# A change to a kernel

A Trainium2 kernel in raw Bass. Each change is traced through the code before it is run; then its result is given, and at the end why.

## The inputs

From the reference program:

~~~python
kernel_name = 'mk_gnn_preln_d2_gnn_r8_3a7a0c'
~~~

The reference program's inputs, by name, type and shape:

~~~text
x: float32 [6250, 512]
src: int32 [100000]
dst: int32 [100000]
edge_attr_4: float32 [100000, 4]
edge_attr_8: float32 [100000, 8]
L0_gnn_W_self: float32 [512, 512]
L0_gnn_b_self: float32 [512]
L0_gnn_W_neigh: float32 [512, 512]
L0_gnn_gamma: float32 [512]
L0_gnn_beta: float32 [512]
L0_gnn_alpha: float32 []
L1_gnn_W_up0: float32 [128, 128]
L1_gnn_W_up1: float32 [128, 128]
L1_gnn_W_mlp1: float32 [8, 64]
L1_gnn_W_mlp2: float32 [64, 64]
L1_gnn_W_mlp3: float32 [64, 64]
L1_gnn_W_mlp4: float32 [64, 512]
L1_gnn_W_out0: float32 [256, 128]
L1_gnn_W_out1: float32 [256, 128]
~~~

## The kernel

This version passes the check below. Parts that the changes do not touch are left out, as marked.

~~~python
import math
from contextlib import ExitStack
import numpy as np
import concourse.bass as bass
from concourse import mybir
F32 = mybir.dt.float32
F32R = mybir.dt.float32r
I32 = mybir.dt.int32
ALU = mybir.AluOpType
ACT = mybir.ActivationFunctionType
AX = mybir.AxisListType
P = 128
N_NODES, D = 6250, 512
N_EDGES = 100000
KC = D // P
NT = -(-N_NODES // P)
NP = NT * P
WINDOW_ROWS = NP + P
TJ = 4
GE = TJ * P
NG = -(-N_EDGES // GE)
MUL = 128
# ... lines 23 to 28 left out
AW = D + 1
NW = NG // 2
B_SLOTS, B_LAG = 4, 4
D_SLOTS, D_LAG = 4, 7
# ... lines 33 to 36 left out
GP = NG // 2
def gnn_kernel(nc, x, src_g, dst_rows, dst_cols, attr_cols, feat_g, w_self, w_neigh, b_self, gamma, beta,
               alpha, w_up0, w_up1, w_mlp1, w_mlp2, w_mlp3, w_mlp4, w_out0, w_out1, out):
    table0 = nc.dram_tensor("table0", (NP, D), F32, kind="Internal").ap()
    table1 = nc.dram_tensor("table1", (NP, D), F32, kind="Internal").ap()
    resid = nc.dram_tensor("resid", (NP, D), F32, kind="Internal").ap()
    acc0 = nc.dram_tensor("acc0", (WINDOW_ROWS, AW), F32, kind="Internal").ap()
    meta = nc.dram_tensor("meta", (2, NG), I32, kind="Internal").ap()
    with ExitStack() as ctx:
        def sb(name, shape, dt=F32):
            return ctx.enter_context(nc.sbuf_tensor(name, shape, dt))
        def sem(name):
            return ctx.enter_context(nc.semaphore(name))
        def carve(arena, sizes):
            views, at = [], 0
            for shape in sizes:
                n = math.prod(shape)
                v = arena[:, at:at + n]
                if len(shape) == 2:
                    v = v.rearrange("p (a b) -> p a b", a=shape[0])
                if len(shape) == 3:
                    v = v.rearrange("p (a b c) -> p a b c", a=shape[0], b=shape[1])
                views.append(v)
                at += n
            assert at <= arena.shape[1], (at, arena.shape)
            return views
        big = sb("big", [P, NT * D])
        sel = sb("sel", [P, 4, TJ * P], F32R)
# ... lines 65 to 71 stand in the diff
        eps_t = sb("eps_t", [P, 1])
        ident = sb("ident", [P, P])
        iota_n = sb("iota_n", [P, P])
        window_start = sb("window_start", [P, NT])
        rel = sb("rel", [P, NG * TJ])
# ... lines 77 to 83 stand in the diff
        rstd = sb("rstd", [P, 2, 1])
        shift = sb("shift", [P, 2, 1])
        stats2 = sb("stats2", [P, 2, 6])
        mean_var2 = sb("mean_var2", [P, 2, 2])
        std2 = sb("std2", [P, 2, 1])
        rstd2 = sb("rstd2", [P, 2, 1])
        shift2 = sb("shift2", [P, 2, 1])
# ... lines 91 to 105 stand in the diff
                  (1, HALF), (1, HALF), (2, HALF), (1, 8 * MUL), (1, 8 * MUL), (2, 4 * MUL),
                  (1, NG * TJ * 4), (1, P), (1, P), (1, P), (1, D), (4, MUL)])
        prod = prod_u[:, :, 0:8 * MUL]
        def u_of(b):
# ... lines 110 to 129 stand in the diff
        s_meta_out = sem("s_meta_out")
        s_meta_in = sem("s_meta_in")
        s_setup = sem("s_setup_chain")
        s_zero = sem("s_zero_rows")
        s_zeroed = sem("s_zero_tile")
        ENGINES = 5
        def barrier(eng, n):
            eng.drain().then_inc(s_bar, 1)
            eng.wait_ge(s_bar, ENGINES * n)
        def hold(eng):
            eng.sem_inc(s_held, 1)
        class Chain:
            def __init__(self, eng, s, base=0):
                self.eng, self.s, self.base, self.n = eng, s, base, 0
            def link(self, ins):
# ... lines 145 to 152 stand in the diff
        a_std = sem("a_std")
        a_shift = sem("a_shift")
        a_h = sem("a_h_ready")
        a_T = sem("a_h_transposed")
        a_Tc = sem("a_h_transposed_copied")
        a_mm = sem("a_products")
# ... lines 159 to 167 stand in the diff
                self.idx_in = [sem(f"{name}_idx_in{s}") for s in range(slots)]
# ... lines 169 to 171 left out
                self.lo = sem(f"{name}_lo")
# ... lines 173 to 179 left out
        bx = EdgeSemsB("bx", 1)
# ... lines 181 to 198 stand in the diff
                self.bufs = min(2, slots)
# ... lines 200 to 222 left out
        dx = EdgeSemsD("dx", 1)
# ... lines 224 to 232 stand in the diff
                        with eng.Fori(0, n_more) as w:
# ... lines 234 to 236 left out
        block = ctx.enter_context(nc.Block())
# ... lines 238 to 267 stand in the diff
                sp.dma_start(src_idx[s][:, :], src_g[bass.ds(g, 1), :, :].rearrange("a p j -> (a p) j")
# ... lines 269 to 272 left out
                    idx_b(bm, k, i, s, k)
# ... lines 274 to 288 stand in the diff
            sp.dma_start(w2_sb[:, 0, :], w_mlp2).then_inc(s_dw, 16)
# ... lines 290 to 306 left out
        def _(pool):
            nc.gpsimd.memset(ident[:, :], 0.0).then_inc(s_pool_const, 1)
            nc.gpsimd.memset(ones[:, :].bitcast(F32), 1.0)
            nc.gpsimd.memset(eps_t[:, :], LN_EPS)
            nc.gpsimd.iota(iota_n[:, :], pattern=[[1, P]], base=0, channel_multiplier=0,
# ... lines 312 to 341 stand in the diff
                pool.wait_ge(rows_free, (k + 1) * per_step)
                hold(pool)
            def gather_tile(x_, table, s, j):
                nc.gpsimd.indirect_dma_start(
                    rows[s][:, j * D:(j + 1) * D], None, table,
                    bass.IndirectOffsetOnAxis(ap=src_idx[s][:, j:j + 1], axis=0)).then_inc(x_.rows_in[s], 16)
# ... lines 348 to 374 left out
            def step_b(i, s):
                k = i * B_SLOTS + s
                known = isinstance(k, int)
                if s % 2 == 0 and not (known and k < B_LAG):
                    add_window(bm, acc0, stage_b, k - B_LAG, s // 2, i * 2 + s // 2 - B_LAG // 2,
                               first=known and k == B_LAG)
# ... lines 381 to 388 left out
            def general_b(x_, g, w, k):
                gather_waits(x_, k, 0, k, x_.summed, 1)
                for j in range(TJ):
                    gather_tile(x_, table0, 0, j)
# ... lines 393 to 437 stand in the diff
            pool.sem_inc(dm.lo_p, RING)
# ... lines 439 to 472 left out
            general_pass(pool, dx, general_d)
# ... lines 474 to 504 stand in the diff
            def b_hi(x_, i, s, k):
# ... lines 506 to 516 left out
            def b_round(i, last=False):
                for s in range(B_SLOTS):
                    k = i * B_SLOTS + s
                    if s == 1:
                        act.wait_ge(b_kept, i + 1)
                        nc.scalar.activation(hT_b[:, 0, :], big[:, bass.ds(i * D, D)], ACT.Copy).then_inc(b_hT, 1)
# ... lines 523 to 533 left out
            def general_b(x_, g, w, k):
                b_hi(x_, k, 0, k)
# ... lines 536 to 584 stand in the diff
            act.sem_inc(dm.sum_copied, 1)
# ... lines 586 to 591 left out
            def silu(x_, n, k, s):
                act.wait_ge(x_.layer[n], k + 1)
                to = (h1[:, 0, :], h2[:, 0, :], h3[:, s, :])[n]
                nc.scalar.activation(to, psum[:, 0, 0:HALF], ACT.Silu, scale=scales[n]).then_inc(x_.act[n], 1)
            def copy_sum(x_, k, w):
                act.wait_ge(x_.tile, k * TJ + TJ + RING)
                act.wait_ge(x_.T, w + 1)
                nc.scalar.activation(sum_sb[:, 0, :], flat[:, 3 * D:5 * D], ACT.Copy).then_inc(x_.sum_copied, 1)
# ... lines 600 to 622 left out
                def has(step):
                    return known is None or 0 <= known + step < NG
# ... lines 625 to 664 left out
            general_pass(act, dx, general_d)
# ... lines 666 to 690 stand in the diff
                                               ALU.subtract))
            full, part = divmod(N_EDGES, P)
# ... lines 693 to 728 stand in the diff
                                        iota_n[:, :].unsqueeze(1).to_broadcast([P, TJ, P]),
# ... lines 730 to 738 left out
            def b_lo(x_, s, k):
                for j in range(TJ):
                    dve.wait_ge(x_.hi, k * TJ + j + 1)
                    b = (s % x_.bufs) * TJ + j
                    nc.vector.tensor_tensor(lo_b[:, b, :], rows[s][:, j * D:(j + 1) * D],
                                            hi_b[:, b, :].bitcast(F32), ALU.subtract).then_inc(x_.lo, 1)
            dve.sem_inc(b_kept, 1)
            with dve.Fori(0, NT) as i:
                for s in range(B_SLOTS):
# ... lines 748 to 751 left out
                    if s == 2:
                        dve.wait_ge(b_self_mm, i + 1)
                        nc.vector.tensor_tensor(self_part[:, bass.ds(i * D, D)], psum[:, 4, :], bias_bc[:, :],
                                                ALU.add).then_inc(b_kept, 1)
            barrier(dve, 2)
            def general_b(x_, g, w, k):
                dve.wait_ge(x_.summed, k + 1)
                select(x_, rel_of_window(x_, g, w, k), 0)
# ... lines 760 to 818 stand in the diff
            nc.vector.tensor_scalar(w4_sb[:, 0, 0:3 * MUL], w4_sb[:, 0, 0:3 * MUL], silu_scale, None, ALU.mult)
            nc.vector.tensor_scalar(w4_sb[:, 0, 3 * MUL:], w4_sb[:, 0, 3 * MUL:], silu_scale / math.sqrt(3.0),
                                    None, ALU.mult)
            nc.vector.tensor_scalar(wout_sb[:, :, :], wout_sb[:, :, :], (2 * MUL) ** -0.5 / AVG_NEIGHBORS,
                                    None, ALU.mult).then_inc(s_dw_scaled, 1)
# ... lines 824 to 826 left out
            def products(x_, g, s, k, j):
# ... lines 828 to 830 left out
                s0, s1 = row[:, 0:MUL], row[:, MUL:]
# ... lines 832 to 885 left out
# ... lines 886 to 909 stand in the diff
            def b_step(x_, s, k, bank, w, parts, first=True, last=True):
# ... lines 911 to 913 left out
                for j in range(TJ):
                    sel_j = sel[:, s, j * P:(j + 1) * P]
                    pe.wait_ge(x_.lo, k * TJ + j + 1)
# ... lines 917 to 922 left out
            def self_product(i):
                pe.wait_ge(b_hT, i + 1)
                for c in range(KC):
                    last = nc.tensor.matmul(psum[:, 4, :], hT_b[:, 0, c * P:(c + 1) * P], ws_sb[:, c, :],
                                            start=(c == 0), stop=(c == KC - 1))
                last.then_inc(b_self_mm, 1)
# ... lines 929 to 933 left out
# ... lines 934 to 957 stand in the diff
# ... lines 958 to 962 left out
            def mlp(x_, n, i, s, k):
# ... lines 964 to 970 left out
                nc.tensor.matmul(psum[:, 0, 0:HALF], w, h, start=True, stop=True).then_inc(x_.layer[n], 1)
# ... lines 972 to 1013 left out
                def has(step):
                    return known is None or 0 <= known + step < NG
# ... lines 1016 to 1095 left out
~~~

## The check

Each version is built for the chip and then run in the instruction-level simulator with its race detector on. The run must end, and the outputs must be finite and agree with the reference within bounds. A version can fail by a data race, a semaphore race, a deadlock, NaN or inf, wrong values, a read of memory that it has not written, or a refusal by the build. The simulator fills memory that was never written with NaN and refuses most reads of bytes that still belong to an earlier tile.

## Change 1, to the kernel above

~~~diff
--- before.py
+++ after.py
@@ -65,7 +65,7 @@
         hi = sb("hi", [P, RING, 8 * MUL], F32R)
         lo = sb("lo", [P, RING, 8 * MUL], F32R)
         ones = sb("ones", [P, 2], F32R)
-        work = sb("work", [P, 2 * KC * D + 10 * D])
+        work = sb("work", [P, KC * D + D + 2 * AW + 2 * TJ * D])
         self_part = big
         bias_bc, gamma_bc, beta_bc = sb("bias_bc", [P, D]), sb("gamma_bc", [P, D]), sb("beta_bc", [P, D])
         alpha_bc = sb("alpha_bc", [P, 1])
@@ -77,7 +77,8 @@
         rel_w = sb("rel_w", [P, TJ])
         src_idx = [sb(f"src_idx{s}", [P, TJ], I32) for s in range(B_SLOTS)]
         meta_row = sb("meta_row", [1, 4 * NG], I32)
-        START, MORE, BEFORE = 0, NG, 2 * NG
+        START, MORE, BEFORE, TOTAL = 0, NG, 2 * NG, 3 * NG
+        FIRST, SPAN = 3 * NG + 1, 3 * NG + 2
         stats = sb("stats", [P, 2, 6])
         mean_var = sb("mean_var", [P, 2, 2])
         std = sb("std", [P, 2, 1])
@@ -91,15 +92,19 @@
         deg = sb("deg", [P, 2, 1])
         rdeg = sb("rdeg", [P, 2, 1])
         w_up = sb("w_up", [P, 2, MUL])
-        ws_sb, wn_sb, xt, ht, h_t, hn_t, res_t = carve(
-            work, [(KC, D), (KC, D), (2, D), (2, D), (2, D), (2, D), (2, D)])
+        ws_sb, wn_sb, xt, ht, h_t = carve(work, [(KC, D), (KC, D), (2, D), (2, D), (2, D)])
         _, hT_b, stage_b, rows_in_work = carve(work, [(KC, D), (1, D), (2, AW), (2, TJ * D)])
         rows_alone = sb("rows_alone", [P, B_SLOTS - 2, TJ * D])
+        hn_t, res_t, dst_r, dst_c, start_c = carve(
+            rows_alone[:, :, :].rearrange("p a b -> p (a b)"), [(2, D), (2, D), (2 * GE,), (NG * TJ,), (NG,)])
+        dst_r_i, dst_c_i, start_bc = dst_r[0:GP, :].bitcast(I32), dst_c.bitcast(I32), start_c.bitcast(I32)
+        up_t = rows_alone[:, 0, 0:2 * D].rearrange("p (a b) -> p a b", a=2)
+        zero = lo[:, 0, 0:AW].bitcast(F32)
         rows = [rows_alone[:, 0, :], rows_alone[:, 1, :], rows_in_work[:, 0, :], rows_in_work[:, 1, :]]
         hi_b = hi[:, :, :].rearrange("p a (b n) -> p (a b) n", b=2)
         lo_b = lo[:, :, :].rearrange("p a (b n) -> p (a b) n", b=2)
-        acc_t, res_c, h0_t, y_t, neg_t, x2_t, h2_t, h2T_t, up_t = carve(
-            work, [(2, AW), (2, D), (2, D), (2, D), (1, D), (2, D), (2, D), (1, D), (2, D)])
+        acc_t, res_c, h0_t, y_t, neg_t, x2_t, h2_t, h2T_t = carve(
+            work, [(2, AW), (2, D), (2, D), (2, D), (1, D), (2, D), (2, D), (1, D)])
         (prod_u, q_t, feat_t, h1, h2, h3, sum_sb, sumT_sb, o_sb, attr, w1_sb, w2_sb, w3_sb, w4_sb,
          wout_sb) = carve(
             big, [(RING, 9 * MUL), (RING, 3 * MUL), (D_SLOTS, HALF),
@@ -110,20 +115,22 @@
             return prod_u[:, b, 8 * MUL:]
         def p1_u(b):
             return prod_u[:, b, :].rearrange("p (c v) -> p c v", v=MUL)[:, 0::8, :]
-        _, dst_r, dst_c, start_c = carve(big, [(AW,), (2 * GE,), (NG * TJ,), (NG,)])
-        dst_r_i, dst_c_i, start_bc = dst_r[0:GP, :].bitcast(I32), dst_c.bitcast(I32), start_c.bitcast(I32)
-        least_g, most_g = sb("least_g", [GP, 2], I32), sb("most_g", [GP, 2], I32)
+        least_g = sb("least_g", [GP, 2], I32)
         least = sb("least", [GP, 2], I32)
         more = sb("more", [GP, 2], I32)
         more_f = sb("more_f", [1, NG])
         zero_f = sb("zero_f", [1, NG])
         prefix_f = sb("prefix_f", [1, NG])
+        from_start, from_end = sb("from_start", [1, NG]), sb("from_end", [1, NG])
+        bound_f = sb("bound_f", [1, 2])
         psum = ctx.enter_context(nc.psum_tensor("psum", [P, 8, D], F32))
         flat = psum[:, :, :].rearrange("p b n -> p (b n)")
         s_bar = sem("s_barrier")
         s_held = sem("s_waits_held")
+        s_wn = sem("s_w_neigh_in")
         s_w = sem("s_weights_in")
-        s_dst = sem("s_dst_in")
+        s_dst = sem("s_dst_rows_in")
+        s_dst_cols = sem("s_dst_columns_in")
         s_const = sem("s_constants_made")
         s_pool_const = sem("s_pool_constants")
         s_meta_made = sem("s_meta_made")
@@ -145,8 +152,17 @@
                 self.n += 1
                 ins.then_inc(self.s, 1)
                 self.eng.wait_ge(self.s, self.base + self.n)
-        def pair(r, s):
-            return r * 2 + s
+        def rounds(eng, step, last):
+            peel = 5
+            for n in range(peel):
+                step(n, n % 2, n // 2)
+            with eng.Fori(peel // 2, NT // 2) as r:
+                step(2 * r + 1, 1, r)
+                step(2 * r + 2, 0, r + 1)
+            for n in range(NT, last):
+                step(n, n % 2, n // 2)
+        def has(n, back=0, least=0):
+            return not isinstance(n, int) or (0 <= n - back < NT and n >= least)
         a_x_in = [sem(f"a_x_in{s}") for s in range(2)]
         a_chain = sem("a_vector_chain")
         a_var = sem("a_variance")
@@ -159,9 +175,8 @@
         a_hn = sem("a_neigh_copied")
         a_kept = sem("a_transposed_kept")
         a_res = sem("a_resid_made")
-        a_res_out = sem("a_resid_out")
-        a_hn_out = sem("a_table_out")
-        a_out_free = sem("a_stored")
+        a_res_out = [sem(f"a_resid_out{s}") for s in range(2)]
+        a_hn_out = [sem(f"a_table_out{s}") for s in range(2)]
         class EdgeSemsB:
             def __init__(self, name, slots):
                 self.slots = slots
@@ -181,18 +196,17 @@
         b_hT = sem("b_hT_taken")
         b_self_mm = sem("b_self_product")
         b_kept = sem("b_self_kept")
-        c_in = [sem(f"c_in{s}") for s in range(2)]
-        c_chain = sem("c_vector_chain")
+        c_acc_in = [sem(f"c_acc_in{s}") for s in range(2)]
+        c_res_in = [sem(f"c_resid_in{s}") for s in range(2)]
+        c_chain_in, c_chain_out = sem("c_vector_chain_in"), sem("c_vector_chain_out")
         c_var, c_std, c_shift, c_y = sem("c_var"), sem("c_std"), sem("c_shift"), sem("c_y")
+        c_affine = sem("c_affine")
         c_var2, c_std2, c_shift2 = sem("c_var2"), sem("c_std2"), sem("c_shift2")
-        c_x2 = sem("c_x2_made")
-        c_h2 = sem("c_h2_made")
+        c_x2, c_h2 = sem("c_x2_made"), sem("c_h2_made")
         c_T, c_Tc, c_up = sem("c_h2_transposed"), sem("c_h2_transposed_copied"), sem("c_up_products")
         c_upc = sem("c_up_copied")
-        c_affine = sem("c_affine")
-        c_x2_out, c_up_out = sem("c_x2_out"), sem("c_table_out")
-        c_x2_free = sem("c_x2_stored")
-        c_up_free = sem("c_up_stored")
+        c_x2_out = [sem(f"c_x2_out{s}") for s in range(2)]
+        c_up_out = [sem(f"c_table_out{s}") for s in range(2)]
         class EdgeSemsD:
             def __init__(self, name, slots):
                 self.slots = slots
@@ -224,9 +238,12 @@
         s_dw = sem("d_weights_in")
         s_dw_scaled = sem("d_weights_scaled")
         def general_pass(eng, x, step):
-            any_more = eng.value_load(meta_row[0:1, 3 * NG:3 * NG + 1], min_val=0, max_val=NG * NT)
+            any_more = eng.value_load(meta_row[0:1, TOTAL:TOTAL + 1], min_val=0, max_val=NG * NT)
             with eng.If(any_more > 0):
-                with eng.Fori(0, NG) as g:
+                first = eng.value_load(meta_row[0:1, FIRST:FIRST + 1], min_val=0, max_val=NG - 1)
+                span = eng.value_load(meta_row[0:1, SPAN:SPAN + 1], min_val=1, max_val=NG)
+                with eng.Fori(0, span) as n:
+                    g = nc.s_assert_within(first + n, 0, NG - 1)
                     n_more = eng.value_load(meta_row[0:1, bass.ds(g + MORE, 1)], min_val=0, max_val=NT - 1)
                     before = eng.value_load(meta_row[0:1, bass.ds(g + BEFORE, 1)], min_val=0, max_val=NG * NT)
                     with eng.If(n_more > 0):
@@ -238,30 +255,41 @@
         @block.sync
         def _(sp):
             sp.dma_start(dst_r_i[:, :], dst_rows).then_inc(s_dst, 16)
-            sp.dma_start(dst_c_i[:, :], dst_cols).then_inc(s_dst, 16)
-            sp.dma_start(wn_sb, w_neigh.rearrange("(c p) n -> p c n", p=P)).then_inc(s_w, 16)
-            sp.dma_start(ws_sb, w_self.rearrange("(c p) n -> p c n", p=P)).then_inc(s_w, 16)
-            sp.dma_start(bias_bc[:, :], b_self).then_inc(s_w, 16)
-            sp.dma_start(gamma_bc[:, :], gamma).then_inc(s_w, 16)
-            sp.dma_start(beta_bc[:, :], beta).then_inc(s_w, 16)
-            sp.dma_start(alpha_bc[:, :], alpha).then_inc(s_w, 16)
-            sp.dma_start(w_up[:, 0, :], w_up0).then_inc(s_w, 16)
-            sp.dma_start(w_up[:, 1, :], w_up1).then_inc(s_w, 16)
-            def load_x(i, s):
-                t = pair(i, s)
-                sp.wait_ge(a_res, t + 1)
-                sp.dma_start(xt[:, s, :], x[bass.ds(t * P, P), :]).then_inc(a_x_in[s], 16)
-            sp.wait_ge(s_meta_made, 1)
-            sp.dma_start(meta[0, :].rearrange("(p c) -> p c", c=2), least[:, :]).then_inc(s_meta_out, 16)
-            sp.dma_start(meta[1, :].rearrange("(p c) -> p c", c=2), more[:, :]).then_inc(s_meta_out, 16)
-            sp.wait_ge(s_meta_out, 32)
-            sp.dma_start(meta_row[0:1, 0:2 * NG], meta.rearrange("(a r) g -> a (r g)", a=1)).then_inc(s_meta_in, 16)
-            sp.dma_start(start_bc[:, :], meta[0, :].partition_broadcast(P)).then_inc(s_meta_in, 16)
-            with sp.Fori(0, NT // 2) as i:
-                for s in range(2):
-                    load_x(i, s)
-            load_x(NT // 2, 0)
-            sp.wait_ge(s_zeroed, 1)
+            def move_a(n, s, r):
+                if has(n, 2):
+                    sp.wait_ge(a_res, n - 1)
+                if has(n):
+                    sp.dma_start(xt[:, s, :], x[bass.ds(n * P, P), :]).then_inc(a_x_in[s], 16)
+                if has(n, 2):
+                    sp.dma_start(resid[bass.ds((n - 2) * P, P), :], res_t[:, s, :]).then_inc(a_res_out[s], 16)
+                if has(n, 4):
+                    sp.wait_ge(a_hn, n - 3)
+                    sp.dma_start(table0[bass.ds((n - 4) * P, P), :], hn_t[:, s, :]).then_inc(a_hn_out[s], 16)
+                if isinstance(n, int) and n == 1:
+                    sp.dma_start(wn_sb, w_neigh.rearrange("(c p) n -> p c n", p=P)).then_inc(s_wn, 16)
+                    sp.dma_start(dst_c_i[:, :], dst_cols).then_inc(s_dst_cols, 16)
+                    load_rest()
+            def load_rest():
+                sp.wait_ge(s_meta_made, 1)
+                sp.dma_start(meta[0, :].rearrange("(p c) -> p c", c=2), least[:, :]).then_inc(s_meta_out, 16)
+                sp.dma_start(meta[1, :].rearrange("(p c) -> p c", c=2), more[:, :]).then_inc(s_meta_out, 16)
+                sp.dma_start(bias_bc[:, :], b_self).then_inc(s_w, 16)
+                sp.dma_start(gamma_bc[:, :], gamma).then_inc(s_w, 16)
+                sp.dma_start(beta_bc[:, :], beta).then_inc(s_w, 16)
+                sp.dma_start(alpha_bc[:, :], alpha).then_inc(s_w, 16)
+                sp.dma_start(w_up[:, 0, :], w_up0).then_inc(s_w, 16)
+                sp.dma_start(w_up[:, 1, :], w_up1).then_inc(s_w, 16)
+                sp.dma_start(ws_sb, w_self.rearrange("(c p) n -> p c n", p=P)).then_inc(s_w, 16)
+                sp.wait_ge(s_meta_out, 32)
+                sp.dma_start(meta_row[0:1, 0:2 * NG], meta.rearrange("(a r) g -> a (r g)", a=1)
+                             ).then_inc(s_meta_in, 16)
+                sp.dma_start(start_bc[:, :], meta[0, :].partition_broadcast(P)).then_inc(s_meta_in, 16)
+            def landed(out_sems):
+                sp.wait_ge(out_sems[0], (NT + 1) // 2 * 16)
+                sp.wait_ge(out_sems[1], NT // 2 * 16)
+            rounds(sp, move_a, NT + 4)
+            landed(a_res_out)
+            landed(a_hn_out)
             barrier(sp, 1)
             def idx_b(x_, g, i, s, k):
                 sp.wait_ge(x_.summed, k + 1)
@@ -274,15 +302,23 @@
             barrier(sp, 2)
             general_pass(sp, bx, lambda x_, g, w, k: idx_b(x_, g, k, 0, k))
             barrier(sp, 3)
-            def load_c(i, s):
-                t = pair(i, s)
-                sp.wait_ge(c_x2, t + 1)
-                sp.dma_start(acc_t[:, s, :], acc0[bass.ds(t * P, P), :]).then_inc(c_in[s], 16)
-                sp.dma_start(res_c[:, s, :], resid[bass.ds(t * P, P), :]).then_inc(c_in[s], 16)
-            with sp.Fori(0, NT // 2) as i:
-                for s in range(2):
-                    load_c(i, s)
-            load_c(NT // 2, 0)
+            def move_c(n, s, r):
+                if has(n):
+                    if has(n, 2):
+                        sp.wait_ge(c_var, n - 1)
+                    sp.dma_start(acc_t[:, s, :], acc0[bass.ds(n * P, P), :]).then_inc(c_acc_in[s], 16)
+                if has(n, 4):
+                    sp.wait_ge(c_x2, n - 3)
+                if has(n, 2):
+                    sp.dma_start(res_c[:, s, :], resid[bass.ds((n - 2) * P, P), :]).then_inc(c_res_in[s], 16)
+                if has(n, 4):
+                    sp.dma_start(out[bass.ds((n - 4) * P, P), :], x2_t[:, s, :]).then_inc(c_x2_out[s], 16)
+                if has(n, 5):
+                    sp.wait_ge(c_upc, n - 4)
+                    sp.dma_start(table1[bass.ds((n - 5) * P, P), :], up_t[:, 1 - s, :]).then_inc(c_up_out[1 - s], 16)
+            rounds(sp, move_c, NT + 5)
+            landed(c_x2_out)
+            landed(c_up_out)
             barrier(sp, 4)
             sp.dma_start(attr[:, 0, :], attr_cols).then_inc(s_dw, 16)
             sp.dma_start(w1_sb[0:2 * BASIS, 0, :], w_mlp1).then_inc(s_dw, 16)
@@ -312,30 +348,18 @@
                            allow_small_or_imprecise_dtypes=True)
             nc.gpsimd.iota(window_start[:, :], pattern=[[P, NT]], base=0, channel_multiplier=0,
                            allow_small_or_imprecise_dtypes=True)
+            nc.gpsimd.iota(from_start[:, :], pattern=[[1, NG]], base=1, channel_multiplier=0,
+                           allow_small_or_imprecise_dtypes=True)
+            nc.gpsimd.iota(from_end[:, :], pattern=[[-1, NG]], base=NG, channel_multiplier=0,
+                           allow_small_or_imprecise_dtypes=True)
             pool.wait_ge(s_pool_const, 1)
             nc.gpsimd.affine_select(out=ident[:, :], in_=ident[:, :], compare_op=ALU.not_equal, fill=1.0,
                                     base=0, pattern=[[-1, P]], channel_multiplier=1).then_inc(s_const, 1)
             pool.wait_ge(s_zeroed, 1)
             with pool.Fori(0, WINDOW_ROWS // P) as t:
-                pool.dma_start(acc0[bass.ds(t * P, P), :], big[:, 0:AW]).then_inc(s_zero, 16)
-            pool.dma_start(out[NP:WINDOW_ROWS, :], big[:, 0:D]).then_inc(s_zero, 16)
+                pool.dma_start(acc0[bass.ds(t * P, P), :], zero).then_inc(s_zero, 16)
+            pool.dma_start(out[NP:WINDOW_ROWS, :], zero[:, 0:D]).then_inc(s_zero, 16)
             pool.wait_ge(s_zero, 16 * (WINDOW_ROWS // P + 1))
-            pool.sem_inc(a_out_free, 2)
-            def store_a(i, s):
-                t = pair(i, s)
-                pool.wait_ge(a_res, t + 3)
-                hold(pool)
-                pool.dma_start(resid[bass.ds(t * P, P), :], res_t[:, s, :]).then_inc(a_res_out, 16)
-                pool.wait_ge(a_hn, t + 3)
-                hold(pool)
-                pool.dma_start(table0[bass.ds(t * P, P), :], hn_t[:, s, :]).then_inc(a_hn_out, 16)
-                pool.wait_ge(a_res_out, t * 16 + 16)
-                pool.wait_ge(a_hn_out, t * 16 + 16)
-                pool.sem_inc(a_out_free, 1)
-            with pool.Fori(0, NT // 2) as i:
-                for s in range(2):
-                    store_a(i, s)
-            store_a(NT // 2, 0)
             barrier(pool, 1)
             def gather_waits(x_, i, s, k, rows_free, per_step):
                 pool.wait_ge(x_.idx_in[s], (i + 1) * 16)
@@ -393,45 +417,12 @@
                 add_window_alone(x_, acc0, stage_b, g, w, k)
             general_pass(pool, bx, general_b)
             barrier(pool, 3)
-            pool.sem_inc(c_x2_free, 2)
-            pool.sem_inc(c_up_free, 2)
-            def affine_c(t, s):
-                for n in range(2):
-                    pool.wait_ge(c_y, t + 1) if n == 0 else pool.wait_ge(c_affine, t * 2 + 1)
-                    nc.gpsimd.tensor_tensor(y_t[:, s, :], y_t[:, s, :], (gamma_bc, beta_bc)[n][:, :],
-                                            (ALU.mult, ALU.add)[n]).then_inc(c_affine, 1)
-            def store_x2(t, s, first=False):
-                if not first:
-                    pool.wait_ge(c_x2_out, t * 16)
-                    pool.sem_inc(c_x2_free, 1)
-                pool.wait_ge(c_x2, t + 3)
-                hold(pool)
-                pool.dma_start(out[bass.ds(t * P, P), :], x2_t[:, s, :]).then_inc(c_x2_out, 16)
-            def store_up(t, s, first=False):
-                if not first:
-                    pool.wait_ge(c_up_out, t * 16)
-                    pool.sem_inc(c_up_free, 1)
-                pool.wait_ge(c_upc, t + 3)
-                hold(pool)
-                pool.dma_start(table1[bass.ds(t * P, P), :], up_t[:, s, :]).then_inc(c_up_out, 16)
-            affine_c(0, 0)
-            affine_c(1, 1)
-            store_x2(0, 0, first=True)
-            affine_c(2, 0)
-            store_x2(1, 1)
-            store_up(0, 0, first=True)
-            with pool.Fori(1, NT // 2) as i:
-                affine_c(i * 2 + 1, 1)
-                store_x2(i * 2, 0)
-                store_up(i * 2 - 1, 1)
-                affine_c(i * 2 + 2, 0)
-                store_x2(i * 2 + 1, 1)
-                store_up(i * 2, 0)
-            store_x2(NT - 1, 0)
-            store_up(NT - 2, 1)
-            store_up(NT - 1, 0)
-            pool.wait_ge(c_x2_out, NT * 16)
-            pool.wait_ge(c_up_out, NT * 16)
+            def affine_c(n, s, r):
+                pool.wait_ge(c_y, n + 1)
+                nc.gpsimd.tensor_tensor(y_t[:, s, :], y_t[:, s, :], gamma_bc[:, :], ALU.mult).then_inc(c_affine, 1)
+                pool.wait_ge(c_affine, n * 2 + 1)
+                nc.gpsimd.tensor_tensor(y_t[:, s, :], y_t[:, s, :], beta_bc[:, :], ALU.add).then_inc(c_affine, 1)
+            rounds(pool, affine_c, NT)
             barrier(pool, 4)
             pool.sem_inc(dm.stage_free, dm.bufs)
             pool.sem_inc(dx.stage_free, dx.bufs)
@@ -474,31 +465,27 @@
         @block.scalar
         def _(act):
             act.wait_ge(s_const, 1)
-            act.sem_inc(a_hn, 2)
-            def a_front(i, s):
-                t = pair(i, s)
-                act.wait_ge(a_var, t + 1)
-                nc.scalar.activation(std[:, s, :], mean_var[:, s, 1:2], ACT.Sqrt, bias=eps_t[:, :]
-                                     ).then_inc(a_std, 1)
-                act.wait_ge(a_shift, t + 1)
-                act.wait_ge(a_res, t + 1)
-                nc.scalar.activation(ht[:, s, :], xt[:, s, :], ACT.Relu, bias=shift[:, s, :],
-                                     scale=rstd[:, s, :]).then_inc(a_h, 1)
-            def a_back(i, s):
-                t = pair(i, s)
-                act.wait_ge(a_T, t + 1)
-                act.wait_ge(a_kept, t + 1)
-                nc.scalar.activation(h_t[:, s, :], psum[:, s, :], ACT.Copy).then_inc(a_Tc, 1)
-                act.wait_ge(a_mm, t + 1)
-                act.wait_ge(a_out_free, t + 1)
-                nc.scalar.activation(hn_t[:, s, :], psum[:, 2 + s, :], ACT.Copy).then_inc(a_hn, 1)
-            a_front(0, 0)
-            with act.Fori(0, NT // 2) as i:
-                a_front(i, 1)
-                a_back(i, 0)
-                a_front(i + 1, 0)
-                a_back(i, 1)
-            a_back(NT // 2, 0)
+            def a_step(n, s, r):
+                if has(n):
+                    act.wait_ge(a_var, n + 1)
+                    nc.scalar.activation(std[:, s, :], mean_var[:, s, 1:2], ACT.Sqrt, bias=eps_t[:, :]
+                                         ).then_inc(a_std, 1)
+                    act.wait_ge(a_shift, n + 1)
+                    if has(n, 2):
+                        act.wait_ge(a_res, n - 1)
+                    nc.scalar.activation(ht[:, s, :], xt[:, s, :], ACT.Relu, bias=shift[:, s, :],
+                                         scale=rstd[:, s, :]).then_inc(a_h, 1)
+                if has(n, 1):
+                    act.wait_ge(a_T, n)
+                    if has(n, 1, least=3):
+                        act.wait_ge(a_kept, n - 2)
+                    nc.scalar.activation(h_t[:, 1 - s, :], psum[:, 1 - s, :], ACT.Copy).then_inc(a_Tc, 1)
+                if has(n, 2):
+                    act.wait_ge(a_mm, n - 1)
+                    if has(n, 2, least=4):
+                        act.wait_ge(a_hn_out[s], (r - 1) * 16)
+                    nc.scalar.activation(hn_t[:, s, :], psum[:, 2 + s, :], ACT.Copy).then_inc(a_hn, 1)
+            rounds(act, a_step, NT + 2)
             barrier(act, 1)
             act.sem_inc(bm.staged, bm.bufs)
             act.sem_inc(bx.staged, bx.bufs)
@@ -536,49 +523,31 @@
                 b_stage(x_, 0, k, k)
             general_pass(act, bx, general_b)
             barrier(act, 3)
-            act.sem_inc(c_h2, 2)
-            act.sem_inc(c_upc, 2)
-            def c_std1(i, s):
-                act.wait_ge(c_var, pair(i, s) + 1)
-                nc.scalar.activation(std[:, s, :], mean_var[:, s, 1:2], ACT.Sqrt, bias=eps_t[:, :]
-                                     ).then_inc(c_std, 1)
-            def c_norm1(i, s):
-                act.wait_ge(c_shift, pair(i, s) + 1)
-                nc.scalar.activation(y_t[:, s, :], h0_t[:, s, :], ACT.Identity, bias=shift[:, s, :],
-                                     scale=rstd[:, s, :]).then_inc(c_y, 1)
-            def c_norm2(i, s):
-                act.wait_ge(c_var2, pair(i, s) + 1)
-                nc.scalar.activation(std2[:, s, :], mean_var2[:, s, 1:2], ACT.Sqrt, bias=eps_t[:, :]
-                                     ).then_inc(c_std2, 1)
-                act.wait_ge(c_shift2, pair(i, s) + 1)
-                nc.scalar.activation(h2_t[:, s, :], x2_t[:, s, :], ACT.Relu, bias=shift2[:, s, :],
-                                     scale=rstd2[:, s, :]).then_inc(c_h2, 1)
-            def c_copy_T(i, s):
-                act.wait_ge(c_T, pair(i, s) + 1)
-                nc.scalar.activation(h2T_t[:, 0, :], psum[:, s, :], ACT.Copy).then_inc(c_Tc, 1)
-            def c_copy_up(i, s):
-                t = pair(i, s)
-                act.wait_ge(c_up, t + 1)
-                act.wait_ge(c_up_free, t + 1)
-                nc.scalar.activation(up_t[:, s, :], psum[:, 2 + s, :], ACT.Copy).then_inc(c_upc, 1)
-            def c_both(i, s, i1, s1, before=None):
-                if before:
-                    c_copy_up(*before)
-                c_std1(i1, s1)
-                c_norm2(i, s)
-                c_norm1(i1, s1)
-                c_copy_T(i, s)
-            c_std1(0, 0)
-            c_norm1(0, 0)
-            c_both(0, 0, 0, 1)
-            c_both(0, 1, 1, 0, before=(0, 0))
-            with act.Fori(1, NT // 2) as i:
-                c_both(i, 0, i, 1, before=(i - 1, 1))
-                c_both(i, 1, i + 1, 0, before=(i, 0))
-            c_copy_up(NT // 2 - 1, 1)
-            c_norm2(NT // 2, 0)
-            c_copy_T(NT // 2, 0)
-            c_copy_up(NT // 2, 0)
+            def c_step(n, s, r):
+                if has(n):
+                    act.wait_ge(c_var, n + 1)
+                    nc.scalar.activation(std[:, s, :], mean_var[:, s, 1:2], ACT.Sqrt, bias=eps_t[:, :]
+                                         ).then_inc(c_std, 1)
+                if has(n, 3):
+                    act.wait_ge(c_up, n - 2)
+                    if has(n, 3, least=5):
+                        act.wait_ge(c_up_out[1 - s], (r - 2 + s) * 16)
+                    nc.scalar.activation(up_t[:, 1 - s, :], psum[:, 3 - s, :], ACT.Copy).then_inc(c_upc, 1)
+                if has(n, 2):
+                    act.wait_ge(c_var2, n - 1)
+                    nc.scalar.activation(std2[:, s, :], mean_var2[:, s, 1:2], ACT.Sqrt, bias=eps_t[:, :]
+                                         ).then_inc(c_std2, 1)
+                if has(n):
+                    act.wait_ge(c_shift, n + 1)
+                    nc.scalar.activation(y_t[:, s, :], h0_t[:, s, :], ACT.Identity, bias=shift[:, s, :],
+                                         scale=rstd[:, s, :]).then_inc(c_y, 1)
+                if has(n, 2):
+                    act.wait_ge(c_shift2, n - 1)
+                    nc.scalar.activation(h2_t[:, s, :], x2_t[:, s, :], ACT.Relu, bias=shift2[:, s, :],
+                                         scale=rstd2[:, s, :]).then_inc(c_h2, 1)
+                    act.wait_ge(c_T, n - 1)
+                    nc.scalar.activation(h2T_t[:, 0, :], psum[:, s, :], ACT.Copy).then_inc(c_Tc, 1)
+            rounds(act, c_step, NT + 3)
             barrier(act, 4)
             act.sem_inc(dm.act[2], 1)
             act.sem_inc(dx.act[2], 1)
@@ -666,25 +635,53 @@
         @block.vector
         def _(dve):
             setup = Chain(dve, s_setup)
-            nc.vector.memset(big[:, 0:AW], 0.0).then_inc(s_zeroed, 1)
-            dve.wait_ge(s_dst, 32)
+            nc.vector.memset(zero, 0.0).then_inc(s_zeroed, 1)
+            dve.wait_ge(s_dst, 16)
             rows2 = dst_r_i[:, :].rearrange("p (c e) -> p c e", c=2)
             setup.link(nc.vector.tensor_reduce(least_g[:, :], rows2, AX.X, ALU.min))
-            setup.link(nc.vector.tensor_reduce(most_g[:, :], rows2, AX.X, ALU.max))
-            for to, v, op in ((least, least_g, ALU.min), (more, most_g, ALU.max)):
-                setup.link(nc.vector.tensor_tensor(to[:, :], v[:, 0:1].to_broadcast([GP, 2]),
-                                                   v[:, 1:2].to_broadcast([GP, 2]), op))
+            setup.link(nc.vector.tensor_reduce(more[:, :], rows2, AX.X, ALU.max))
+            setup.link(nc.vector.tensor_tensor(least[:, :], least_g[:, 0:1].to_broadcast([GP, 2]),
+                                               least_g[:, 1:2].to_broadcast([GP, 2]), ALU.min))
             setup.link(nc.vector.tensor_tensor(more[:, :], more[:, :], least[:, :], ALU.subtract))
             nc.vector.tensor_scalar(more[:, :], more[:, :], int(math.log2(P)), None, ALU.arith_shift_right
                                     ).then_inc(s_meta_made, 1)
+            def a_step(n, s, r):
+                if has(n):
+                    chain = Chain(dve, a_chain, n * 2)
+                    dve.wait_ge(a_x_in[s], (r + 1) * 16)
+                    chain.link(nc.vector.bn_stats(stats[:, s, :], xt[:, s, :]))
+                    hold(dve)
+                    nc.vector.bn_aggr(mean_var[:, s, :], stats[:, s, :]).then_inc(a_var, 1)
+                    dve.wait_ge(a_std, n + 1)
+                    chain.link(nc.vector.reciprocal(rstd[:, s, :], std[:, s, :]))
+                    nc.vector.tensor_scalar(shift[:, s, :], mean_var[:, s, 0:1], rstd[:, s, :], -1.0,
+                                            ALU.mult, ALU.mult).then_inc(a_shift, 1)
+                if has(n, 1):
+                    dve.wait_ge(a_Tc, n)
+                    nc.vector.tensor_copy(big[:, bass.ds((n - 1) * D, D)], h_t[:, 1 - s, :]).then_inc(a_kept, 1)
+                if has(n):
+                    dve.wait_ge(a_h, n + 1)
+                    if has(n, 2):
+                        dve.wait_ge(a_res_out[s], r * 16)
+                    nc.vector.tensor_tensor(res_t[:, s, :], xt[:, s, :], ht[:, s, :], ALU.add).then_inc(a_res, 1)
+            rounds(dve, a_step, NT + 1)
+            dve.wait_ge(s_dst_cols, 16)
             dve.wait_ge(s_meta_in, 32)
             setup.link(nc.vector.memset(zero_f[:, :], 0.0))
             setup.link(nc.vector.tensor_copy(more_f[:, :], meta_row[0:1, MORE:MORE + NG]))
             setup.link(nc.vector.tensor_tensor_scan(prefix_f[:, :], more_f[:, :], zero_f[:, :], 0.0,
                                                     ALU.add, ALU.add))
-            setup.link(nc.vector.tensor_copy(meta_row[0:1, 3 * NG:3 * NG + 1], prefix_f[0:1, NG - 1:NG]))
+            setup.link(nc.vector.tensor_copy(meta_row[0:1, TOTAL:TOTAL + 1], prefix_f[0:1, NG - 1:NG]))
             setup.link(nc.vector.tensor_tensor(meta_row[0:1, BEFORE:BEFORE + NG], prefix_f[:, :], more_f[:, :],
                                                ALU.subtract))
+            setup.link(nc.vector.tensor_scalar(more_f[:, :], more_f[:, :], 1.0, None, ALU.min))
+            for n, v in enumerate((from_end, from_start)):
+                setup.link(nc.vector.tensor_tensor(v[:, :], v[:, :], more_f[:, :], ALU.mult))
+                setup.link(nc.vector.tensor_reduce(bound_f[:, n:n + 1], v[:, :], AX.X, ALU.max))
+            setup.link(nc.vector.tensor_scalar(meta_row[0:1, FIRST:FIRST + 1], bound_f[:, 0:1], -1.0, float(NG),
+                                               ALU.mult, ALU.add))
+            setup.link(nc.vector.tensor_scalar(meta_row[0:1, SPAN:SPAN + 1], bound_f[:, 1:2], bound_f[:, 0:1],
+                                               -float(NG), ALU.add, ALU.add))
             start_v = start_bc[:, :].unsqueeze(2).to_broadcast([P, NG, TJ])
             setup.link(nc.vector.tensor_tensor(rel[:, :].rearrange("p (g j) -> p g j", j=TJ),
                                                dst_c_i[:, :].rearrange("p (g j) -> p g j", j=TJ), start_v,
@@ -693,36 +690,8 @@
             for p0 in range(part, P, 32):
                 setup.link(nc.vector.memset(rel[p0:p0 + 32, full:full + 1], DEAD))
             setup.link(nc.vector.memset(rel[:, full + 1:], DEAD))
-            dve.wait_ge(s_w, 8 * 16)
-            setup.link(nc.vector.tensor_scalar(w_up[:, :, :], w_up[:, :, :], MUL ** -0.5, None, ALU.mult))
-            dve.wait_ge(s_zero, 16 * (WINDOW_ROWS // P + 1))
-            dve.sem_inc(a_res, 2)
-            dve.sem_inc(a_kept, 2)
-            def a_front(i, s):
-                t = pair(i, s)
-                chain = Chain(dve, a_chain, t * 2)
-                dve.wait_ge(a_x_in[s], (i + 1) * 16)
-                chain.link(nc.vector.bn_stats(stats[:, s, :], xt[:, s, :]))
-                hold(dve)
-                nc.vector.bn_aggr(mean_var[:, s, :], stats[:, s, :]).then_inc(a_var, 1)
-                dve.wait_ge(a_std, t + 1)
-                chain.link(nc.vector.reciprocal(rstd[:, s, :], std[:, s, :]))
-                nc.vector.tensor_scalar(shift[:, s, :], mean_var[:, s, 0:1], rstd[:, s, :], -1.0,
-                                        ALU.mult, ALU.mult).then_inc(a_shift, 1)
-            def a_back(i, s):
-                t = pair(i, s)
-                dve.wait_ge(a_h, t + 1)
-                dve.wait_ge(a_out_free, t + 1)
-                nc.vector.tensor_tensor(res_t[:, s, :], xt[:, s, :], ht[:, s, :], ALU.add).then_inc(a_res, 1)
-                dve.wait_ge(a_Tc, t + 1)
-                nc.vector.tensor_copy(big[:, bass.ds(t * D, D)], h_t[:, s, :]).then_inc(a_kept, 1)
-            a_front(0, 0)
-            with dve.Fori(0, NT // 2) as i:
-                a_front(i, 1)
-                a_back(i, 0)
-                a_front(i + 1, 0)
-                a_back(i, 1)
-            a_back(NT // 2, 0)
+            dve.wait_ge(s_w, 7 * 16)
+            nc.vector.tensor_scalar(w_up[:, :, :], w_up[:, :, :], MUL ** -0.5, None, ALU.mult)
             barrier(dve, 1)
             def select(x_, rel_of, s):
                 nc.vector.tensor_tensor(sel[:, s, :].rearrange("p (j n) -> p j n", j=TJ),
@@ -760,59 +729,47 @@
                 b_lo(x_, 0, k)
             general_pass(dve, bx, general_b)
             barrier(dve, 3)
-            dve.sem_inc(c_x2, 2)
-            IN_LINKS, OUT_LINKS = 5, 4
-            def c_in_a(chain, i, s):
-                t = pair(i, s)
-                dve.wait_ge(c_in[s], (i + 1) * 32)
-                chain.link(nc.vector.tensor_scalar(deg[:, s, :], acc_t[:, s, D:AW], 1.0, None, ALU.max))
-                chain.link(nc.vector.reciprocal(rdeg[:, s, :], deg[:, s, :]))
-                chain.link(nc.vector.scalar_tensor_tensor(
-                    h0_t[:, s, :], acc_t[:, s, 0:D], rdeg[:, s, :], self_part[:, bass.ds(t * D, D)],
-                    ALU.mult, ALU.add))
-                chain.link(nc.vector.bn_stats(stats[:, s, :], h0_t[:, s, :]))
-                hold(dve)
-                nc.vector.bn_aggr(mean_var[:, s, :], stats[:, s, :]).then_inc(c_var, 1)
-            def c_in_b(chain, i, s):
-                dve.wait_ge(c_std, pair(i, s) + 1)
-                chain.link(nc.vector.reciprocal(rstd[:, s, :], std[:, s, :]))
-                nc.vector.tensor_scalar(shift[:, s, :], mean_var[:, s, 0:1], rstd[:, s, :], -1.0,
-                                        ALU.mult, ALU.mult).then_inc(c_shift, 1)
-            def c_out_c(chain, i, s):
-                t = pair(i, s)
-                y = y_t[:, s, :]
-                dve.wait_ge(c_affine, t * 2 + 2)
-                chain.link(nc.vector.tensor_scalar(neg_t[:, 0, :], y, 0.0, alpha_bc[:, :], ALU.min, ALU.mult))
-                chain.link(nc.vector.scalar_tensor_tensor(y, y, 0.0, neg_t[:, 0, :], ALU.max, ALU.add))
-                dve.wait_ge(c_x2_free, t + 1)
-                dve.wait_ge(c_h2, t + 1)
-                nc.vector.tensor_tensor(x2_t[:, s, :], y, res_c[:, s, :], ALU.add).then_inc(c_x2, 1)
-                dve.wait_ge(c_x2, t + 3)
-                chain.link(nc.vector.bn_stats(stats2[:, s, :], x2_t[:, s, :]))
-                hold(dve)
-                nc.vector.bn_aggr(mean_var2[:, s, :], stats2[:, s, :]).then_inc(c_var2, 1)
-            def c_out_d(chain, i, s):
-                dve.wait_ge(c_std2, pair(i, s) + 1)
-                chain.link(nc.vector.reciprocal(rstd2[:, s, :], std2[:, s, :]))
-                nc.vector.tensor_scalar(shift2[:, s, :], mean_var2[:, s, 0:1], rstd2[:, s, :], -1.0,
-                                        ALU.mult, ALU.mult).then_inc(c_shift2, 1)
-            def c_both(i, s, i1, s1):
-                chain = Chain(dve, c_chain, pair(i, s) * (IN_LINKS + OUT_LINKS) + IN_LINKS)
-                c_in_a(chain, i1, s1)
-                c_out_c(chain, i, s)
-                c_out_d(chain, i, s)
-                c_in_b(chain, i1, s1)
-                assert chain.n == IN_LINKS + OUT_LINKS
-            chain = Chain(dve, c_chain)
-            c_in_a(chain, 0, 0)
-            c_in_b(chain, 0, 0)
-            assert chain.n == IN_LINKS
-            with dve.Fori(0, NT // 2) as i:
-                c_both(i, 0, i, 1)
-                c_both(i, 1, i + 1, 0)
-            chain = Chain(dve, c_chain, (NT - 1) * (IN_LINKS + OUT_LINKS) + IN_LINKS)
-            c_out_c(chain, NT // 2, 0)
-            c_out_d(chain, NT // 2, 0)
+            def c_step(n, s, r):
+                if has(n, 2):
+                    dve.wait_ge(c_affine, n * 2 - 2)
+                if has(n):
+                    chain_in = Chain(dve, c_chain_in, n * 5)
+                    dve.wait_ge(c_acc_in[s], (r + 1) * 16)
+                    chain_in.link(nc.vector.tensor_scalar(deg[:, s, :], acc_t[:, s, D:AW], 1.0, None, ALU.max))
+                    chain_in.link(nc.vector.reciprocal(rdeg[:, s, :], deg[:, s, :]))
+                    chain_in.link(nc.vector.scalar_tensor_tensor(
+                        h0_t[:, s, :], acc_t[:, s, 0:D], rdeg[:, s, :], self_part[:, bass.ds(n * D, D)],
+                        ALU.mult, ALU.add))
+                    chain_in.link(nc.vector.bn_stats(stats[:, s, :], h0_t[:, s, :]))
+                    hold(dve)
+                    nc.vector.bn_aggr(mean_var[:, s, :], stats[:, s, :]).then_inc(c_var, 1)
+                if has(n, 2):
+                    chain_out = Chain(dve, c_chain_out, (n - 2) * 4)
+                    y = y_t[:, s, :]
+                    chain_out.link(nc.vector.tensor_scalar(neg_t[:, 0, :], y, 0.0, alpha_bc[:, :], ALU.min, ALU.mult))
+                    chain_out.link(nc.vector.scalar_tensor_tensor(y, y, 0.0, neg_t[:, 0, :], ALU.max, ALU.add))
+                    dve.wait_ge(c_res_in[s], r * 16)
+                    if has(n, 2, least=4):
+                        dve.wait_ge(c_x2_out[s], (r - 1) * 16)
+                        dve.wait_ge(c_h2, n - 3)
+                    nc.vector.tensor_tensor(x2_t[:, s, :], y, res_c[:, s, :], ALU.add).then_inc(c_x2, 1)
+                    dve.wait_ge(c_x2, n - 1)
+                    chain_out.link(nc.vector.bn_stats(stats2[:, s, :], x2_t[:, s, :]))
+                    hold(dve)
+                    nc.vector.bn_aggr(mean_var2[:, s, :], stats2[:, s, :]).then_inc(c_var2, 1)
+                if has(n):
+                    dve.wait_ge(c_std, n + 1)
+                    chain_in.link(nc.vector.reciprocal(rstd[:, s, :], std[:, s, :]))
+                    nc.vector.tensor_scalar(shift[:, s, :], mean_var[:, s, 0:1], rstd[:, s, :], -1.0,
+                                            ALU.mult, ALU.mult).then_inc(c_shift, 1)
+                    assert chain_in.n == 5
+                if has(n, 2):
+                    dve.wait_ge(c_std2, n - 1)
+                    chain_out.link(nc.vector.reciprocal(rstd2[:, s, :], std2[:, s, :]))
+                    nc.vector.tensor_scalar(shift2[:, s, :], mean_var2[:, s, 0:1], rstd2[:, s, :], -1.0,
+                                            ALU.mult, ALU.mult).then_inc(c_shift2, 1)
+                    assert chain_out.n == 4
+            rounds(dve, c_step, NT + 2)
             barrier(dve, 4)
             dve.wait_ge(s_dw, 7 * 16)
             silu_scale = SILU_2MOM * HID ** -0.5
@@ -886,24 +843,23 @@
         @block.tensor
         def _(pe):
             pe.wait_ge(s_const, 1)
-            pe.wait_ge(s_w, 8 * 16)
-            def a_step(i, s):
-                t = pair(i, s)
-                pe.wait_ge(a_h, t + 1)
-                for c in range(KC):
-                    last = nc.tensor.transpose(psum[:, s, c * P:(c + 1) * P], ht[:, s, c * P:(c + 1) * P],
-                                               ident[:, :])
-                last.then_inc(a_T, 1)
-                pe.wait_ge(a_Tc, t + 1)
-                pe.wait_ge(a_hn, t + 1)
-                for c in range(KC):
-                    last = nc.tensor.matmul(psum[:, 2 + s, :], h_t[:, s, c * P:(c + 1) * P], wn_sb[:, c, :],
-                                            start=(c == 0), stop=(c == KC - 1))
-                last.then_inc(a_mm, 1)
-            with pe.Fori(0, NT // 2) as i:
-                for s in range(2):
-                    a_step(i, s)
-            a_step(NT // 2, 0)
+            pe.wait_ge(s_wn, 16)
+            def a_step(n, s, r):
+                if has(n):
+                    pe.wait_ge(a_h, n + 1)
+                    for c in range(KC):
+                        last = nc.tensor.transpose(psum[:, s, c * P:(c + 1) * P], ht[:, s, c * P:(c + 1) * P],
+                                                   ident[:, :])
+                    last.then_inc(a_T, 1)
+                if has(n, 1):
+                    pe.wait_ge(a_Tc, n)
+                    if has(n, 1, least=3):
+                        pe.wait_ge(a_hn, n - 2)
+                    for c in range(KC):
+                        last = nc.tensor.matmul(psum[:, 3 - s, :], h_t[:, 1 - s, c * P:(c + 1) * P],
+                                                wn_sb[:, c, :], start=(c == 0), stop=(c == KC - 1))
+                    last.then_inc(a_mm, 1)
+            rounds(pe, a_step, NT + 1)
             barrier(pe, 1)
             pe.sem_inc(bm.summed, bm.slots)
             pe.sem_inc(bx.summed, bx.slots)
@@ -934,24 +890,21 @@
             barrier(pe, 2)
             general_pass(pe, bx, lambda x_, g, w, k: b_step(x_, 0, k, 0, k, 0))
             barrier(pe, 3)
-            def c_step(i, s):
-                t = pair(i, s)
-                pe.wait_ge(c_h2, t + 3)
+            def c_step(n, s, r):
+                pe.wait_ge(c_h2, n + 1)
                 h = h2_t[:, s, :]
                 nc.tensor.transpose(psum[:, s, 0:P], h[:, 0:MUL], ident[:, :])
                 for m in range(3):
                     last = nc.tensor.transpose(psum[:, s, (m + 1) * P:(m + 2) * P], h[:, MUL + m::3], ident[:, :])
                 last.then_inc(c_T, 1)
-                pe.wait_ge(c_Tc, t + 1)
-                pe.wait_ge(c_upc, t + 1)
+                pe.wait_ge(c_Tc, n + 1)
+                if has(n, 2):
+                    pe.wait_ge(c_upc, n - 1)
                 for m in range(4):
                     last = nc.tensor.matmul(psum[:, 2 + s, m * MUL:(m + 1) * MUL], h2T_t[:, 0, m * P:(m + 1) * P],
                                             w_up[:, min(m, 1), :], start=True, stop=True)
                 last.then_inc(c_up, 1)
-            with pe.Fori(0, NT // 2) as i:
-                for s in range(2):
-                    c_step(i, s)
-            c_step(NT // 2, 0)
+            rounds(pe, c_step, NT)
             barrier(pe, 4)
             pe.wait_ge(s_dw_scaled, 1)
             pe.sem_inc(dm.tile, RING)
~~~

### Trace

1. Hunks in order.
- `work` shrinks. Offsets TOTAL, FIRST and SPAN are added in `meta_row`.
- The arenas are recarved: `hn_t`, `res_t`, `dst_*`, `start_c` and `up_t` sit in `rows_alone`, and `zero` sits in `lo`. `most_g` goes; `from_start`, `from_end` and `bound_f` come.
- `pair` becomes `rounds` and `has`. Output semaphores are split per slot, and `s_wn` and `s_dst_cols` are new.
- `general_pass` loops over `span` from `first`.
- SP issues phase A and C loads and stores; pool keeps zeroing and `affine_c`.
- ACT, DVE and PE are restaged for A and C. Group `more` is now taken per group.

2. Sizes. NT=49, NG=196, GP=98, AW=513. `work` is 2048+512+1026+4096 = 7682 elements. The three carves need 7168, 7682 and 7170. `rows_alone` has 4096; its carve needs 1024+1024+1024+784+196 = 4052. `zero` takes 513 of the 1024 elements of `lo[:, 0]`. `work` falls by 1534 elements, more than the small rows add, so SBUF use falls.

3. `rounds`. Peeled n=0..4, then r=2..23 gives n=5,6 up to 47,48, then n=49 up to last-1. The second call passes r+1, so r = n//2 and s = n%2 always. Symbolic n is 5..48, where every `has` used (back up to 5, least up to 5) is truly true. The unconditional True is therefore sound.

4. Do overlays collide in phase A? `dst_r` occupies 2048..3071, `dst_c` ..3855 and `start_c` ..4051, all apart from `hn_t` and `res_t` at 0..2047. Gathers into `rows_alone` come after barrier 1. SP reaches it past `landed(...)`, and DVE past its `rel` reads. `big` is written by `a_kept` with no zero wait, but the zero DMAs now read `lo`, and pool waits on all of `s_zero` before barrier 1. That closes the removed waits.

5. Setup start. SP loads x0 and x1, then `load_rest` waits `s_meta_made`. DVE needs only `s_dst` ≥ 16 for that, so there is no cycle. `s_w` gets bias, gamma, beta, alpha, two w_up and ws: seven, matching `7 * 16`. PE waits `s_wn`; ws is read only after barrier 1, which DVE enters past `s_w`.

6. Phase A waits, tile t in slot t%2.
- xt: SP at n waits `a_res` ≥ n-1, so tile n-2 has been read by DVE and, through `a_h`, by ACT.
- res_t: DVE at n waits `a_res_out[s]` ≥ 16r; stores of tiles s..n-2 number r (n=3: 1; n=20: 10).
- ht: the PE read of tile n-2 is covered by ACT's `a_T` wait in step n-1.
- h_t: at n=3 ACT waits `a_kept` 1, and `a_mm` 1 was met in step 2.
- hn_t: at n=4 the wait is 16, for tile 0, which SP stores in move 4; at n=50 it is 24·16, for even tiles up to 46.

7. Phase A PSUM. Transposes use bank s, products bank 3-s. PE overwrites bank s at n after `a_Tc` ≥ n-1. It overwrites bank 3-s after `a_hn` ≥ n-2, which is tile n-3's copy. The Trainium skill (PSUM page) asks for synchronisation by bank, and every pair has it.

8. Can phase A stick? SP move n needs DVE step n-2 and ACT step n-2. ACT's last wait in step n needs SP move n and PE step n-1. DVE step n needs ACT's second part, which needs PE's transpose of n-1 and `a_kept` n-2. All dependencies point backward or earlier within the step. Tail: tile 48 is kept at n=49, copied at 50 and stored at 52; `landed` wants 25 and 24 stores, as issued.

9. Metadata. `more` is now each group's own maximum minus the pair's least. The general pass walks each g with its own `n_more`, so windows beyond a group's maximum are skipped and none is lost. With flags, bound0 = NG-first and bound1 = last+1; FIRST = NG-bound0 and SPAN = bound1+bound0-NG. With no flag set, FIRST is 196, but both loads stand under `any_more > 0`. Every DVE step here after the `s_meta_in` wait is linked, and `more_f` is clamped only after BEFORE is made.

10. Is `from_start` ordered before DVE reads it, with no direct wait? The pool iotas precede the `affine_select` that raises `s_const`; ACT waits on that before any `a_std`, and DVE waits on `a_std`. The skill's GPSIMD page lets a Q7 core run ahead into the next instruction. Still, each core runs its own in order, and `affine_select` completes only when all eight have signalled. The chain holds.

11. Phase C, inputs. acc_t[s] reloads after `c_var` ≥ n-1. res_c[s] for tile n-2 reloads after `c_x2` ≥ n-3. DVE waits 16(r+1) and 16r, the exact load counts. h0_t, rstd and mean_var are rewritten after `c_affine` ≥ 2n-2, which implies ACT's normalisation of tile n-2. Chains have 5 and 4 links on separate semaphores, with bases 5n and 4(n-2).

12. Does ACT overwrite y_t[s] while DVE still uses it? ACT's write at n follows `c_var2` ≥ n-1, which follows the x2 operation of tile n-2. x2_t waits on store n-4 and on `c_h2` n-3. h2T_t, a single buffer, is rewritten after `c_up` ≥ n-2, the products of tile n-3. h2_t is covered by `c_T` of step n-2.

13. up_t count (r-2+s). n=5: 1 (tile 0); n=6: 1 (tile 1); n=7: 2 (tiles 0, 2); n=51: 24 (even tiles up to 46). SP stores tile n-5 in move n after `c_upc` ≥ n-4, from ACT step n-2. PE's bank 2+s waits `c_upc` ≥ n-1. DVE raises `c_var`, `c_var2`, `c_shift`, `c_shift2` in the order ACT asks for them, with the `c_std` and `c_std2` answers between. No cycle appears.

14. In-flight DMAs per semaphore. The skill's DMA page warns about two DMAs sharing one. Each per-slot stream of phases A and C issues its next only after a consumer has waited on the previous one; shared `s_w`, `s_meta_out` and `s_meta_in` are waited at full totals.

15. Builder matters. `s_assert_within` and the dynamic `Fori(0, span)` are not settled by the Trainium skill, though `Fori(0, n_more)` already takes a register bound. Whether omitted lines still name `pair` or `most_g` cannot be seen. The local `has(step)` definitions are nested deeper and do not shadow the new one in `a_step` or `c_step`.

16. Weighing. No fault was found. The riskiest new access is the DVE read of `from_end` before barrier 1, closed by `act.wait_ge(s_const, 1)` through `dve.wait_ge(a_std, n + 1)`. Residual risk lies in the builder call and unseen names. The forecast is a pass.

Verdict before the run: it passes the check (chance of passing: 86 in 100).

### Result

The version passed the check.

## Why change 1 passed

A near version failed with a semaphore race:

~~~text
SemaphoreRace: DVE (I-3635) waits for semaphore $104 s_dst_in >= 16, which can be met by SP (I-52) (incremented it to 16) and also by SP (I-56) (incremented it to 32): on hardware the wait may pass after either.
~~~

From that version to this one:

~~~diff
--- before.py
+++ after.py
@@ -130,5 +130,6 @@
         s_wn = sem("s_w_neigh_in")
         s_w = sem("s_weights_in")
-        s_dst = sem("s_dst_in")
+        s_dst = sem("s_dst_rows_in")
+        s_dst_cols = sem("s_dst_columns_in")
         s_const = sem("s_constants_made")
         s_pool_const = sem("s_pool_constants")
@@ -267,5 +268,5 @@
                 if isinstance(n, int) and n == 1:
                     sp.dma_start(wn_sb, w_neigh.rearrange("(c p) n -> p c n", p=P)).then_inc(s_wn, 16)
-                    sp.dma_start(dst_c_i[:, :], dst_cols).then_inc(s_dst, 16)
+                    sp.dma_start(dst_c_i[:, :], dst_cols).then_inc(s_dst_cols, 16)
                     load_rest()
             def load_rest():
@@ -665,5 +666,5 @@
                     nc.vector.tensor_tensor(res_t[:, s, :], xt[:, s, :], ht[:, s, :], ALU.add).then_inc(a_res, 1)
             rounds(dve, a_step, NT + 1)
-            dve.wait_ge(s_dst, 32)
+            dve.wait_ge(s_dst_cols, 16)
             dve.wait_ge(s_meta_in, 32)
             setup.link(nc.vector.memset(zero_f[:, :], 0.0))
~~~

The easiest break was the pair of destination loads. SP issues `dst_rows` first, then `dst_cols` in `move_a` at n = 1. Nothing between them waits for the first load or for DVE's wait; `load_rest()` waits on `s_meta_made` only afterwards. DVE meanwhile needs the rows alone: `dve.wait_ge(s_dst, 16)` stands before the reduction of `rows2`.

In the near version both loads raised `s_dst`. Its message says so: the DVE wait for 16 "can be met by SP (I-52) (incremented it to 16) and also by SP (I-56) (incremented it to 32)". Likely I-52 is the rows load and I-56 the columns load.

Here `.then_inc(s_dst_cols, 16)` leaves `s_dst` one producer, and the columns get `dve.wait_ge(s_dst_cols, 16)` before `rel` is built. The rule comes from the message. The Trainium skill's DMA page gives the chip's side: a DMA's engines finish independently, so increments of two in flight can add up to 16 before the first has landed. DVE could then reduce stale rows into wrong windows (not run on a chip).

The old kernel also put both on one semaphore but waited once, for 32, the full total.

The trace in hindsight. The counts that carry the pass recount correctly: seven loads on `s_w`, `a_res_out` at 16r, `a_hn_out` at 24·16 for n = 50, and `(r-2+s)` giving 1, 1, 2, 24. The closest step is 5, "DVE needs only `s_dst` ≥ 16", but it uses this against a cycle. Step 14 raises the shared-semaphore rule and lists `s_w`, `s_meta_out` and `s_meta_in`, yet leaves out `s_dst` and `s_dst_cols`, the pair where the near version broke. The real risk was therefore stated in general and not closed by its line. Step 15 left `s_assert_within`, the dynamic `Fori(0, span)` and unseen names open; the result settles that the build accepts them.

To carry over. When a change splits one full-total wait on a DMA semaphore into an early partial wait and a later one, check that every later DMA on that semaphore is ordered after the early wait, or after the increments that this wait counts; otherwise put the later loads on a semaphore of their own, or keep the wait for the full total.
